# A change to a kernel

A Trainium2 kernel in raw Bass. Each change is traced through the code before it is run; then its result is given, and at the end why.

## The inputs

The reference program's inputs, by name, type and shape:

~~~text
x: float32 [2, 1024, 256]
ctx_1024: float32 [2, 77, 256]
mask_BxS2_bk0: bool [2, 77]
mask_Bx1xS2_if1: int32 [2, 1, 77]
L0_xattn_g1: float32 [256]
L0_xattn_b1: float32 [256]
L0_xattn_g2: float32 [256]
L0_xattn_b2: float32 [256]
L0_xattn_Wq: float32 [256, 1024]
L0_xattn_Wkv: float32 [256, 2048]
L0_xattn_Wout: float32 [1024, 256]
L0_ffn_gate_w: float32 [8, 256]
L0_ffn_expert_bias: float32 [8]
L0_ffn_w_up: float32 [8, 352, 256]
L0_ffn_w_down: float32 [8, 256, 352]
L0_ffn_shared_w_up: float32 [352, 256]
L0_ffn_shared_w_down: float32 [256, 352]
L1_xattn_Wq: float32 [256, 256]
L1_xattn_Wk: float32 [256, 256]
L1_xattn_Wv: float32 [256, 256]
L1_xattn_Wo: float32 [256, 256]
L1_ffn_w_gate: float32 [768, 256]
L1_ffn_w_up: float32 [768, 256]
L1_ffn_w_down: float32 [256, 768]
~~~

## The kernel

This version passes the check below. Parts that the changes do not touch are left out, as marked.

~~~python
from contextlib import ExitStack
import concourse.bass as bass
from concourse import mybir
ALU = mybir.AluOpType
ACT = mybir.ActivationFunctionType
AX = mybir.AxisListType
F32 = mybir.dt.float32
F32R = mybir.dt.float32r
BF16 = mybir.dt.bfloat16
I32 = mybir.dt.int32
U8 = mybir.dt.uint8
RMAX = bass.bass_isa.ReduceOp.max
ds = bass.ds
P = 128
B = 2
S = 1024
C = 77
CP = C + 1
D = 256
KT = D // P
NT = B * S // P
TB = 512
NTB = B * S // TB
EPS = 1e-5
MASKED = -1e30
class Alloc:
    def __init__(self, nc, stack, tag):
        self.nc, self.stack, self.tag = nc, stack, tag
        self.sems = []
        stack.callback(self.clear)
    def clear(self):
        if self.sems:
            self.nc.clear_and_free_semaphores(self.sems)
            self.nc.all_engine_barrier()
    def sb(self, name, shape, dt=F32):
        return self.stack.enter_context(self.nc.sbuf_tensor(f"{self.tag}_{name}", shape, dt))
    def ps(self, name, shape, dt=F32):
        return self.stack.enter_context(self.nc.psum_tensor(f"{self.tag}_{name}", shape, dt))
    def sem(self, name):
        self.sems.append(self.nc.alloc_semaphore(f"{self.tag}_{name}"))
# ... lines 41 to 50 stand in the diff
        def _(sp):
# ... lines 52 to 66 stand in the diff
        stats = al.sb("stats", [P, NT + B, 6])
        mv = al.sb("mv", [P, NT + B, 2])
        rstd = al.sb("rstd", [P, NT + B])
        eps = al.sb("eps", [P, 1])
        ptr = [al.ps(f"ptr{i}", [P, KT, 2 * P]) for i in range(4)]
        eps_set = al.sem("eps_set")
        stats_done = al.sem("stats_done")
        var_done = al.sem("var_done")
# ... lines 75 to 84 stand in the diff
        if twice:
            ctx_dram, ctx_h, ctx_l, par_dram = twice
            c_in = al.sb("c_in", [P, B, D])
            cn = al.sb("cn", [P, B, D])
            par = al.sb("par", [P, 4, KT])
# ... lines 90 to 185 stand in the diff
                                            y[:, 2 * g + i, k * P:(k + 1) * P], ident[:, :])
                last.then_inc(turned, 1)
# ... lines 188 to 203 stand in the diff
        v_act = al.sem("v_act")
        v_dve = al.sem("v_dve")
        stored = [al.sem(f"stored{i}") for i in range(2)]
        block = stack.enter_context(nc.Block())
# ... lines 208 to 214 stand in the diff
                    sp.wait_ge(v_dve, g * 2 + (i + 1 + 2))
                    sp.dma_start(v_dram[ds(g * 2 + i, 1), :, :].rearrange("o p n -> (o p) n"),
                                 vs[i][:, :]).then_inc(stored[i], 16)
            for b in range(B):
                sp.wait_ge(v_act, NT + b + 1 + 2)
                sp.wait_ge(v_dve, NT + b + 1 + 2)
                sp.dma_start(v_dram[NT + b, 0:C, :], vs[b][0:C, :]).then_inc(stored[b], 16)
            for i in range(2):
                sp.wait_ge(stored[i], 16 * (TILES // 2))
        @block.vector
        def _(dve):
            dve.sem_inc(v_dve, 2)
            dve.wait_ge(w_in, 16)
            nc.vector.tensor_copy(wh[:, :, :], raw[:, :, :]).then_inc(w_split, 1)
            dve.wait_ge(w_split, 1)
            nc.vector.tensor_tensor(wl[:, :, :], raw[:, :, :], f32(wh[:, :, :]), ALU.subtract).then_inc(w_split, 1)
            def leave(g, first):
                for i in range(2):
                    dve.wait_ge(mm_done, g * 2 + (i + 1 + 1))
                    if not first:
                        dve.wait_ge(stored[i], g * 16)
                    nc.vector.tensor_copy(vs[i][:, 0:TB], pv[i][0][:, :]).then_inc(v_dve, 1)
            leave(0, True)
            with dve.Fori(1, NT // 2) as g:
                leave(g, False)
            for b in range(B):
                dve.wait_ge(mm_done, NT + b + 1 + 1)
                dve.wait_ge(stored[b], NT // 2 * 16)
                nc.vector.tensor_copy(vs[b][0:C, 0:TB], pv[b][0][0:C, :]).then_inc(v_dve, 1)
        @block.scalar
        def _(act):
            act.sem_inc(v_act, 2)
            def move(g, first):
                for i in range(2):
                    act.wait_ge(mm_done, g * 2 + 1)
                    col = (g * 2 + i) * P
                    nc.scalar.activation(zs[i][:, 0, :, :], f32(yh[:, :, :])[:, :, ds(col, P)], ACT.Copy)
                    nc.scalar.activation(zs[i][:, 1, :, :], f32(yl[:, :, :])[:, :, ds(col, P)], ACT.Copy).then_inc(z_ready, 1)
                for i in range(2):
                    act.wait_ge(mm_done, g * 2 + (i + 1 + 1))
                    if not first:
                        act.wait_ge(stored[i], g * 16)
                    nc.scalar.activation(vs[i][:, TB:2 * TB], pv[i][1][:, :], ACT.Copy).then_inc(v_act, 1)
            move(0, True)
            with act.Fori(1, NT // 2) as g:
                move(g, False)
            for b in range(B):
                act.wait_ge(mm_done, NT + b + 1 + 1)
                act.wait_ge(stored[b], NT // 2 * 16)
                nc.scalar.activation(vs[b][0:C, TB:2 * TB], pv[b][1][0:C, :], ACT.Copy).then_inc(v_act, 1)
        @block.tensor
        def _(pe):
            pe.sem_inc(mm_done, 1)
            pe.wait_ge(w_split, 2)
            def tile(i, rows, high, low):
                for n in range(2):
                    cols = slice(n * TB, (n + 1) * TB)
# ... lines 272 to 284 left out
            for b in range(B):
                tile(b, C, lambda k: ctx_h[:, k, b, 0:C], lambda k: ctx_l[:, k, b, 0:C])
UNITS = 4
PAIRS = H0 // 2
PSLOTS = 6
NORM_STEP = 4
SIDE_BANKS = 3
def side_jobs(j):
# ... lines 293 to 295 left out
    if j % 2:
        return [m[0:2], m[2:5], m[5:6] + sum_, m[6:8], m[8:10], m[10:13], m[13:16] + context, turn + q, out]
# ... lines 298 to 304 stand in the diff
    first_job = [sum(len(s) for u in plan[:j] for s in u) for j in range(UNITS)]
    prologue = ([("k", 0), ("k", 1), ("k", 2), ("q", 0), ("q", 1)] + [("max", i) for i in range(16)]
                + [("cmax", 0), ("cmax", 1), ("turn", 0)])
    PRO = len(prologue)
    on_dve = [sum(kind != "sum" for kind, _ in flat[:n]) for n in range(JOBS + 1)]
    DVE_JOBS = on_dve[JOBS]
    sums = [n for n, (kind, _) in enumerate(flat) if kind == "sum"]
    SPLITS = sum(kind in "qk" for kind, _ in flat)
    PRO_SPLITS = sum(kind in "qk" for kind, _ in prologue)
    splits = [("q" if kind == "q" else "k") for kind, _ in prologue + flat if kind in "qk"]
# ... lines 315 to 319 left out
    def user_before(n):
        back = next(m for m in range(1, JOBS) if ((n - m) % JOBS) % SIDE_BANKS == n % SIDE_BANKS)
# ... lines 322 to 328 stand in the diff
        KW = S + CP
        q12 = [[al.sb(f"q{s}{h}", [P, 2, TB], F32R) for h in range(2)] for s in range(2)]
        q1, q2 = ([[t[:, n, :] for t in slot] for slot in q12] for n in range(2))
# ... lines 332 to 347 left out
        mrow = al.sb("mrow", [1, B, 4, CP], F32R)
        mcol = al.sb("mcol", [P, B])
# ... lines 350 to 356 stand in the diff
        init_dve = al.sem("init_dve")
        wh_done = al.sem("wh_done")
# ... lines 359 to 373 left out
        block = stack.enter_context(nc.Block())
        HALF = slice(0, DH)
        LOWER = slice(DH, P)
# ... lines 377 to 386 stand in the diff
                rows = v_dram[b * (NKT - 1):(b + 1) * (NKT - 1), :, ds(pair * P, P)]
                sp.dma_start(v[b][:, 0:NKT - 1, :], rows.rearrange("t p n -> p t n")).then_inc(v_in[b], 16)
                sp.dma_start(v[b][0:C, NKT - 1, :], v_dram[NT + b, 0:C, ds(pair * P, P)]).then_inc(v_in[b], 16)
            def row_of_maxima(n, slot):
                sp.wait_ge(side_done, n + 1)
                for h in range(2):
                    sp.dma_start(f32(q2[slot][h][DH:DH + 1, :]).rearrange("o (t p) -> o t p", p=P),
                                 f32(maxrow[4 * h:4 * h + 4, :])).then_inc(row_in, 16)
            def move(kind, i, highs, n, slot, kslot):
                w = CP if (kind, i) == ("k", 2) else TB
                cols = slice(i * TB, i * TB + w)
                sp.wait_ge(high_done, highs)
                for h in range(2):
                    src = f32(stage[slot][rows_of[h], 0, 0:w])
                    if kind == "q":
                        sp.dma_start(f32(q12[i % 2][h][HALF, :, :]),
                                     src.unsqueeze(1).to_broadcast([DH, 2, TB])).then_inc(moved[slot], 16)
                    else:
                        for half in (HALF, LOWER):
                            sp.dma_start(f32(k1[kslot][h][half, cols]), src).then_inc(moved[slot], 16)
                sp.wait_ge(side_done, n)
                for h in range(2):
                    src = f32(stage[slot][rows_of[h], 1, 0:w])
                    dst = q1[i % 2][h][LOWER, :] if kind == "q" else k2[kslot][h][HALF, cols]
                    sp.dma_start(f32(dst), src).then_inc(moved[slot], 16)
            load_values(0, 0)
            load_values(1, 0)
            sp.dma_start(wo[:, 1:PAIRS + 1, :], wout.rearrange("(n p) d -> p n d", p=P)).then_inc(wo_in, 16)
# ... lines 415 to 575 left out
            def normalise(units):
                dve.wait_ge(sum_done, units + 1)
                dve.wait_ge(o_copied, units + 1)
                nc.vector.tensor_tensor(o_norm[:, :], o_raw[:, :], o_inv[:, :], ALU.mult).then_inc(norm_done, 1)
# ... lines 580 to 742 left out
E = 8
HID = 352
# ... lines 745 to 768 stand in the diff
        biased = al.sb("biased", [P, NT, E])
        best = al.sb("best", [P, NT])
        tied = al.sb("tied", [P, NT, E])
        first = al.sb("first", [P, NT])
        hot = [al.sb(f"hot{i}", [P, NT, E]) for i in range(2)]
        weight = al.sb("weight", [P, NT, E])
        wrow = al.sb("wrow", [P, B * S], F32R)
        routed = [al.sb(f"routed{i}", [P, KT, TB], BF16) for i in range(2)]
        hidden = [al.sb(f"hidden{i}", [P, HT, TB], BF16) for i in range(2)]
        s_hidden = al.sb("s_hidden", [P, HT, TB])
        pg = [al.ps(f"pg{i}", [P, TB]) for i in range(4)]
# ... lines 780 to 786 stand in the diff
        turned = al.sem("turned")
        exp_done = al.sem("exp_done")
# ... lines 789 to 800 left out
        relu_done = al.sem("relu_done")
        sq_done = al.sem("sq_done")
# ... lines 803 to 822 stand in the diff
            nc.gpsimd.memset(f32(wrow[:, :]), 0.0).then_inc(cast_down, 1)
            pool.wait_ge(down_in, 16 * HT)
            for i in range(HT):
                nc.gpsimd.tensor_copy(down[0:HR[i], i, :, :], down_raw[0:HR[i], i, :, :]).then_inc(cast_down, 1)
        @block.scalar
        def _(act):
            act.sem_inc(relu_done, 1)
            for i in range(NTB):
                act.wait_ge(logit_ready, i + 1)
                nc.scalar.activation(logits[:, i * TB:(i + 1) * TB], pg[i][0:E, :], ACT.Copy).then_inc(logit_done, 1)
            act.wait_ge(turned, 1)
            nc.scalar.activation(score[:, :, :], pt[:, :, :], ACT.Exp, scale=-1.0).then_inc(exp_done, 1)
            act.wait_ge(up_in, 16 * KT)
            for k in range(KT):
                nc.scalar.activation(up[:, k, :, :], up_raw[:, k, :, :], ACT.Copy).then_inc(cast_up, 1)
            for i in range(NTB):
                act.wait_ge(wturned, i + 1)
                nc.scalar.activation(wrow[0:E, i * TB:(i + 1) * TB], pg[i][0:E, :], ACT.Copy).then_inc(w_high, 1)
            with act.Fori(0, NTB) as tb:
                for pos in range(E + 1):
                    e = pos - 1
                    for i in range(HT):
                        act.wait_ge(up_ready, tb * ((E + 1) * HT) + (pos * HT + i + 1 + 1))
                        if i == 0:
                            act.wait_ge(down_done, tb * (E + 1) + (max(e, 0) + 1))
                        dst = s_hidden if pos == 0 else hidden[e % 2]
                        nc.scalar.activation(dst[0:HR[i], i, :], pup[i][0:HR[i], :], ACT.Relu).then_inc(relu_done, 1)
        @block.vector
        def _(dve):
# ... lines 852 to 918 left out
        def _(pe):
# ... lines 920 to 946 left out
            def upward(tb, pos):
                if pos:
                    pe.wait_ge(in_ready, tb * E + (pos + 1))
                for i in range(HT):
                    cols = slice(i * P, i * P + HR[i])
# ... lines 952 to 984 left out
HG = 4
HM = P // DK
# ... lines 987 to 1002 stand in the diff
        ones = al.sb("ones", [1, P], F32R)
        kt = al.sb("kt", [P, 2, B, C])
        vt = al.sb("vt", [P, 2, B, C])
        kb = al.sb("kb", [P, B, 2, HM, C])
        vb = al.sb("vb", [P, B, 2, HM, C])
        vw = al.sb("vw", [P, B, H1, D])
        vwt = al.sb("vwt", [P, B, NC, D])
        qt = al.sb("qt", [P, 2, S])
# ... lines 1011 to 1013 left out
        prt = [al.sb(f"prt{i}", [P, NC, P]) for i in range(2)]
# ... lines 1015 to 1021 stand in the diff
        vb_done = al.sem("vb_done")
# ... lines 1023 to 1032 left out
        turned = al.sem("turned")
# ... lines 1034 to 1036 left out
        block = stack.enter_context(nc.Block())
        TILES = S // P
# ... lines 1039 to 1049 stand in the diff
            sp.wait_ge(vw_out, 16 * B)
            for b in range(B):
                full = (NC - 1) * P
                sp.dma_start(vwt[:, b, 0:NC - 1, :], vw_dram[b, 0:full, :].rearrange("(c p) d -> p c d", p=P)).then_inc(vw_back, 16)
                sp.dma_start(vwt[0:LAST_C, b, NC - 1, :], vw_dram[b, full:HC, :]).then_inc(vw_back, 16)
        @block.gpsimd
        def _(pool):
            pool.sem_inc(norm_done, 1)
            with pool.Fori(0, B) as b:
                for i in range(TILES):
                    n = b * TILES + i
                    p = pr[i % 2]
                    pool.wait_ge(inv_done, n + 1)
                    nc.gpsimd.tensor_tensor(p[:, :, :], p[:, :, :],
                                            tot[i % 2][:, :].unsqueeze(2).to_broadcast([P, H1, C]),
                                            ALU.mult).then_inc(norm_done, 1)
        @block.scalar
        def _(act):
            act.sem_inc(prt_done, 1)
            act.wait_ge(ct_turned, 1)
            nc.scalar.activation(ct[:, :, :, :], ps[:, 0, 0:KT * B * C].rearrange("p (k b c) -> p k b c", k=KT, b=B),
                                 ACT.Copy).then_inc(ct_done, 1)
            for i in range(4):
                dst = (kt, vt)[i // 2]
                act.wait_ge(kv_ready, i + 1)
                nc.scalar.activation(dst[:, i % 2, :, :], ps[:, i, 0:B * C].rearrange("p (b c) -> p b c", b=B),
                                     ACT.Copy).then_inc(kv_done, 1)
            for n in range(B * H1):
                act.wait_ge(vw_ready, n + 1)
                nc.scalar.activation(vw[0:C, n // H1, n % H1, :], ptr[0:C, n % 3, 0:2, :].rearrange("p a b -> p (a b)"),
                                     ACT.Copy).then_inc(vw_done, 1)
            with act.Fori(0, B) as b:
                for i in range(4):
                    act.wait_ge(q_ready, b * 4 + i + 1)
                    nc.scalar.activation(qt[:, i // 2, (i % 2) * TB:(i % 2 + 1) * TB], ps[:, i, :], ACT.Copy,
                                         scale=0.25).then_inc(q_done, 1)
# ... lines 1086 to 1226 left out
FT = FF // P
# ... lines 1228 to 1233 left out
def quantised_ffn_phase(nc, w_gate, w_up, w_down, yt, xh, xl, x, ident, out):
    with ExitStack() as stack:
        al = Alloc(nc, stack, "ffn")
# ... lines 1237 to 1246 left out
        scale = al.sb("scale", [P, 5])
        inv = al.sb("inv", [P, 5])
        magic = al.sb("magic", [P, 1])
        raw = [gate[:, 0, 0:FT * D].rearrange("p (t d) -> p t d", t=FT),
               gate[:, 1, 0:FT * D].rearrange("p (t d) -> p t d", t=FT),
               gate[:, 2, 0:FT * D].rearrange("p (t d) -> p t d", t=FT)]
        tmp = [upv[:, i, 0:FT * D].rearrange("p (t d) -> p t d", t=FT) for i in range(3)]
        pm = [al.ps(f"pm{i}", [P, TB]) for i in range(8)]
        w_in = al.sem("w_in")
# ... lines 1256 to 1279 left out
        y_done = al.sem("y_done")
        stored = al.sem("stored")
        block = stack.enter_context(nc.Block())
        X, G, U, GS, O = range(5)
        CHUNKS = 3
        CW = FT * B * S // (NTB * CHUNKS)
        gate_flat = gate[:, :, :].rearrange("p t n -> p (t n)")
        sig = yt[:, :, :].rearrange("p k n -> p (k n)").rearrange("p (s w) -> p s w", w=CW)
        @block.sync
        def _(sp):
            for i, w in enumerate((w_gate, w_up)):
                sp.dma_start(raw[i], w.rearrange("(t p) d -> p t d", p=P)).then_inc(w_in, 16)
            sp.dma_start(raw[2].rearrange("p t d -> p (t d)").rearrange("p (t f) -> p t f", t=KT),
                         w_down.rearrange("(t p) f -> p t f", p=P)).then_inc(w_in, 16)
            for b in range(B):
                dst = out[b].rearrange("(h t p) d -> h p t d", p=P, h=2)
                for h in range(2):
                    n = 2 * b + h
                    sp.wait_ge(y_done, 2 * (n + 1))
                    sp.dma_start(dst[h], x[:, 4 * n:4 * n + 4, :]).then_inc(stored, 16)
            sp.wait_ge(stored, 64)
        @block.gpsimd
        def _(pool):
            def over_partitions(n):
                pool.wait_ge(peaks, n + 1)
                nc.gpsimd.partition_all_reduce(scale[:, n:n + 1], peak1[:, n:n + 1], P, RMAX).then_inc(peak_all, 1)
            pool.sem_inc(p_done, CHUNKS)
            over_partitions(X)
            over_partitions(G)
            with pool.Fori(0, NTB) as tb:
                for i in range(CHUNKS):
                    pool.wait_ge(sg_int, tb * CHUNKS + (i + 1))
                    part = gate_flat[:, ds((tb * CHUNKS + i) * CW, CW)]
                    nc.gpsimd.tensor_tensor(part, part, sig[:, i, :], ALU.mult).then_inc(p_done, 1)
            for n in (U, GS, O):
                over_partitions(n)
        @block.scalar
        def _(act):
            act.sem_inc(up_out, FT)
            done = 0
            for n, (dst, count) in enumerate(((wt_h[0], 3), (wt_h[1], 3), (wd, 3))):
                for i in range(count):
                    done += 1
                    act.wait_ge(w_turned, done)
                    src = pm[(done - 1) % 8]
                    if n < 2:
                        for k in range(KT):
                            last = nc.scalar.activation(dst[:, k, i * 2 * P:(i + 1) * 2 * P],
                                                        src[:, k * 2 * P:(k + 1) * 2 * P], ACT.Copy)
                    else:
                        last = nc.scalar.activation(dst[:, 2 * i:2 * i + 2, :].rearrange("p t d -> p (t d)"),
# ... lines 1331 to 1353 stand in the diff
                rounded(0)
                leave(upv, NTB * FT, tb, 4)
                rounded(1)
                sigmoid(0)
                leave(upv, NTB * FT, tb, 5)
# ... lines 1359 to 1362 left out
            for t in range(FT + 1):
                if t < FT:
                    nc.scalar.activation(upv[:, t, :], upv[:, t, :], ACT.Identity, bias=magic[:, :],
                                         scale=inv[:, U:U + 1]).then_inc(u_round, 1)
                if t:
                    act.wait_ge(scaled, GS + 1)
                    nc.scalar.activation(gate[:, t - 1, :], gate[:, t - 1, :], ACT.Identity, bias=magic[:, :],
                                         scale=inv[:, GS:GS + 1]).then_inc(p_round, 1)
            act.wait_ge(scaled, O + 1)
            for n in range(NTB):
                cols = slice(n * TB, (n + 1) * TB)
                nc.scalar.activation(gate[:, :, cols], gate[:, :, cols], ACT.Identity, bias=magic[:, :],
                                     scale=inv[:, O:O + 1]).then_inc(o_round, 1)
        @block.vector
        def _(dve):
# ... lines 1378 to 1488 left out
        def _(pe):
            done = 0
            for n in range(3):
                pe.wait_ge(w_quant, n + 1)
                for i in range(3):
# ... lines 1494 to 1496 left out
                    for a in range(2):
                        for b in range(2):
                            if n < 2:
                                src, at = tmp[n][:, 2 * i + b, a * P:(a + 1) * P], (a * 2 + b) * P
                            else:
                                flat = tmp[2].rearrange("p t d -> p (t d)").rearrange("p (t f) -> p t f", t=KT)
                                f = 2 * i + a
                                src, at = flat[:, b, f * P:(f + 1) * P], (a * 2 + b) * P
# ... lines 1505 to 1510 left out
            for n in range(2):
                with pe.Fori(0, NTB) as tb:
                    for t in range(FT):
                        pe.wait_ge(up_out, tb * FT + (n * NTB * FT + t + 1))
# ... lines 1515 to 1520 left out
            pe.wait_ge(up_out, 2 * NTB * FT + FT)
            for n in range(NTB):
                pe.wait_ge(o_int, n + 1)
                for i in range(2):
                    if 2 * n + i >= 4:
                        pe.wait_ge(y_done, 2 * n + i - 3)
                    bank = pm[(2 * n + i) % 4]
                    for a in range(2):
                        tile = 2 * i + a
                        for f in range(FT):
                            at = n * TB + tile * P
                            last = pe.matmul(bank[:, a * D:(a + 1) * D], gate[:, f, at:at + P], wd[:, f, :],
                                             start=(a == 0 and f == 0), stop=(f == FT - 1), skip_group_check=True)
                    last.then_inc(y_ready, 1)
def cross_attention_and_experts_twice(nc, a, out):
    v_dram = nc.dram_tensor("v_scratch", (NT + B, P, INNER), F32, kind="Internal").ap()
    vw_dram = nc.dram_tensor("vw_scratch", (B, HC, D), F32, kind="Internal").ap()
    with ExitStack() as stack:
        al = Alloc(nc, stack, "res")
        x = al.sb("x", [P, NT, D])
# ... lines 1541 to 1564 stand in the diff
    import concourse.bacc as _bacc
    from concourse import mybir as _mybir
    from concourse.bass_utils import run_bass_kernel_spmd as _run
    g = {k: _np.ascontiguousarray(v) for k, v in inputs.items()}
    mask = g["mask_BxS2_bk0"]
    rank = _np.ascontiguousarray(_np.broadcast_to(_np.arange(E, 0, -1, dtype=_np.float32), (P, E)))
    pick = _np.zeros((P, E, P), _np.float32)
    head = _np.zeros((P, HM), _np.float32)
    for e in range(E):
        pick[e, e] = pick[LOW_ROW + e, e] = 1.0
    for h in range(HM):
# ... lines 1576 to 1600 left out
~~~

## The check

Each version is built for the chip and then run in the instruction-level simulator with its race detector on. The run must end, and the outputs must be finite and agree with the reference within bounds. A version can fail by a data race, a semaphore race, a deadlock, NaN or inf, wrong values, a read of memory that it has not written, or a refusal by the build. The simulator fills memory that was never written with NaN and refuses most reads of bytes that still belong to an earlier tile. The race detector takes semaphore waits and drains, with what follows from them, as order. Queue order serves between TensorE's matmuls and transposes, except in the row-tile case below; on another engine it does not order a compute instruction's write after an earlier compute instruction's read, whatever the distance. It also counts as data races, when nothing orders them, two engines on one PSUM bank and 32-partition quadrant, reads included; two matmuls from different row tiles of one tiling mode into one bank and quadrant; and two Pool instructions in which different Q7 cores both read or both write the same 16 partitions, the cores being counted from each operand's start partition. A wait on an engine's compute instruction covers its earlier compute instructions. Most reads of SBUF or PSUM bytes last written under another tensor's name are refused, padding included.

## Change 1, to the kernel above

~~~diff
--- before.py
+++ after.py
@@ -41,10 +41,9 @@
         return self.sems[-1]
 def f32(ap):
     return ap.bitcast(F32)
-def load_phase(nc, x_dram, x, ident):
+def load_phase(nc, x_dram, x, x_in, ident):
     with ExitStack() as stack:
         al = Alloc(nc, stack, "load")
-        x_in = al.sem("x_in")
         ident_zero = al.sem("ident_zero")
         block = stack.enter_context(nc.Block())
         @block.sync
@@ -52,15 +51,14 @@
             for b in range(B):
                 n = NT // B
                 sp.dma_start(x[:, b * n:(b + 1) * n, :],
-                             x_dram[b].rearrange("(t p) d -> p t d", p=P)).then_inc(x_in, 16)
-            sp.wait_ge(x_in, 32)
+                             x_dram[b].rearrange("(t p) d -> p t d", p=P)).then_inc(x_in[b], 16)
         @block.gpsimd
         def _(pool):
             nc.gpsimd.memset(ident[:, :], 0.0).then_inc(ident_zero, 1)
             pool.wait_ge(ident_zero, 1)
             nc.gpsimd.affine_select(out=ident[:, :], in_=ident[:, :], compare_op=ALU.not_equal, fill=1.0,
                                     base=0, pattern=[[-1, P]], channel_multiplier=1)
-def norm_phase(nc, tag, x, ident, yt, yh, yl, twice=None):
+def norm_phase(nc, tag, x, ident, yt, yh, yl, prefetch, x_in=None, twice=None):
     with ExitStack() as stack:
         al = Alloc(nc, stack, tag)
         y = al.sb("y", [P, NT, D])
@@ -75,10 +73,12 @@
         std_done = al.sem("std_done")
         rstd_done = al.sem("rstd_done")
         y_done = al.sem("y_done")
+        z_done = al.sem("z_done")
         turned = al.sem("turned")
         yt_done = al.sem("yt_done")
         yh_done = al.sem("yh_done")
         par_in = al.sem("par_in")
+        c_ready = al.sem("c_ready")
         cpad = al.sem("cpad")
         cturned = al.sem("cturned")
         ct_done = al.sem("ct_done")
@@ -90,96 +90,133 @@
             ct = al.sb("ct", [P, KT, B, CP])
             pct = al.ps("pct", [P, KT, B, CP])
         block = stack.enter_context(nc.Block())
-        rounds = 2 if twice else 1
-        G = NT // 2
-        if twice:
-            @block.sync
-            def _(sp):
+        GT = 4
+        GROUPS = NT // GT
+        BANKS = NT // 2
+        @block.sync
+        def _(sp):
+            if twice:
                 sp.dma_start(par[:, :, :], par_dram).then_inc(par_in, 16)
                 sp.dma_start(c_in[0:C, :, :], ctx_dram.rearrange("b s d -> s b d")).then_inc(par_in, 16)
+            for dst, src, sem in prefetch:
+                sp.dma_start(dst, src).then_inc(sem, 16)
+            if twice:
                 sp.wait_ge(par_in, 32)
         @block.vector
         def _(dve):
             nc.vector.memset(eps[:, :], EPS).then_inc(eps_set, 1)
-            def moments(src, rows, n, first, count, done):
-                with dve.Fori(0, count) as t:
-                    nc.vector.bn_stats(stats[0:rows, ds(t + first, 1), :], src[0:rows, ds(t, 1), :]).then_inc(stats_done, 1)
-                dve.wait_ge(stats_done, done + count)
-                for t in range(first, first + count):
-                    nc.vector.bn_aggr(mv[0:rows, t, :], stats[0:rows, t, :]).then_inc(var_done, 1)
-                dve.wait_ge(std_done, n)
-                r = rstd[0:rows, first:first + count]
-                nc.vector.reciprocal(r, r).then_inc(rstd_done, 1)
-                dve.wait_ge(rstd_done, n)
-            def normalise(dst, src, rows, first, count):
-                with dve.Fori(0, count) as t:
-                    nc.vector.tensor_scalar(dst[0:rows, ds(t, 1), :], src[0:rows, ds(t, 1), :],
-                                            mv[0:rows, ds(t + first, 1), 0:1], rstd[0:rows, ds(t + first, 1)],
-                                            ALU.subtract, ALU.mult).then_inc(y_done, 1)
-            moments(x, P, 1, 0, NT, 0)
-            normalise(y, x, P, 0, NT)
+            tiles = rounds = 0
+            def moments(src, rows, slot, first, count):
+                nonlocal tiles
+                for t in range(count):
+                    nc.vector.bn_stats(stats[0:rows, slot + t, :], src[0:rows, first + t, :]).then_inc(stats_done, 1)
+                tiles += count
+                dve.wait_ge(stats_done, tiles)
+                for t in range(slot, slot + count):
+                    last = nc.vector.bn_aggr(mv[0:rows, t, :], stats[0:rows, t, :])
+                last.then_inc(var_done, 1)
+            def normalise(dst, src, rows, slot, first, count, done):
+                nonlocal rounds
+                rounds += 1
+                dve.wait_ge(std_done, rounds)
+                part = rstd[0:rows, slot:slot + count]
+                nc.vector.reciprocal(part, part).then_inc(rstd_done, 1)
+                dve.wait_ge(rstd_done, rounds)
+                for t in range(count):
+                    nc.vector.tensor_scalar(dst[0:rows, first + t, :], src[0:rows, first + t, :],
+                                            mv[0:rows, slot + t, 0:1], rstd[0:rows, slot + t:slot + t + 1],
+                                            ALU.subtract, ALU.mult).then_inc(done, 1)
+            def low(bank):
+                dve.wait_ge(yh_done, bank + 1)
+                cols = slice(bank * 2 * P, (bank + 1) * 2 * P)
+                nc.vector.tensor_tensor(yl[:, :, cols], yt[:, :, cols], f32(yh[:, :, cols]), ALU.subtract)
+            if x_in:
+                dve.wait_ge(x_in[0], 16)
+            moments(x, P, 0, 0, GT)
             if twice:
                 dve.wait_ge(par_in, 32)
-                moments(c_in, C, 2, NT, B, NT)
-                normalise(cn, c_in, C, NT, B)
+                moments(c_in, C, NT, 0, B)
                 nc.vector.memset(ct[:, :, :, :], 0.0).then_inc(cpad, 1)
-                dve.wait_ge(y_done, NT)
-                moments(y, P, 3, 0, NT, NT + B)
-                normalise(y, y, P, 0, NT)
+            for g in range(GROUPS):
+                normalise(y, x, P, g * GT, g * GT, GT, y_done if twice else z_done)
+                if twice and g == 0:
+                    normalise(cn, c_in, C, NT, 0, B, c_ready)
+                if g + 1 < GROUPS:
+                    if x_in and (g + 1) * GT == NT // B:
+                        dve.wait_ge(x_in[1], 16)
+                    moments(x, P, (g + 1) * GT, (g + 1) * GT, GT)
+                if twice:
+                    dve.wait_ge(y_done, (g + 1) * GT)
+                    moments(y, P, g * GT, g * GT, GT)
+                    if yh is not None and g:
+                        low(2 * g - 2)
+                        low(2 * g - 1)
+                    normalise(y, y, P, g * GT, g * GT, GT, z_done)
+                elif yh is not None and g:
+                    low(2 * g - 2)
+                    low(2 * g - 1)
             if yh is not None:
-                with dve.Fori(0, G) as g:
-                    dve.wait_ge(yt_done, g * KT + KT)
-                    part = yt[:, :, ds(g * 2 * P, 2 * P)]
-                    nc.vector.tensor_copy(yh[:, :, ds(g * 2 * P, 2 * P)], part).then_inc(yh_done, 1)
-                    dve.wait_ge(yh_done, g + 1)
-                    nc.vector.tensor_tensor(yl[:, :, ds(g * 2 * P, 2 * P)], part,
-                                            f32(yh[:, :, :])[:, :, ds(g * 2 * P, 2 * P)], ALU.subtract)
+                low(BANKS - 2)
+                low(BANKS - 1)
             if twice:
                 dve.wait_ge(ct_done, KT)
                 nc.vector.tensor_copy(ctx_h[:, :, :, :], ct[:, :, :, :]).then_inc(yh_done, 1)
-                dve.wait_ge(yh_done, G + 1)
+                dve.wait_ge(yh_done, BANKS + 1)
                 nc.vector.tensor_tensor(ctx_l[:, :, :, :], ct[:, :, :, :], f32(ctx_h[:, :, :, :]), ALU.subtract)
         @block.scalar
         def _(act):
+            rounds = 0
+            def root(rows, slot, count):
+                nonlocal rounds
+                rounds += 1
+                act.wait_ge(var_done, rounds)
+                nc.scalar.activation(rstd[0:rows, slot:slot + count], mv[0:rows, slot:slot + count, 1], ACT.Sqrt,
+                                     bias=eps[0:rows, :]).then_inc(std_done, 1)
+            def leave(bank):
+                act.wait_ge(turned, bank + 1)
+                cols = slice(bank * 2 * P, (bank + 1) * 2 * P)
+                for dst in (yt, yh):
+                    if dst is None:
+                        continue
+                    if twice:
+                        for k in range(KT):
+                            last = nc.scalar.activation(dst[:, k, cols], ptr[bank % 4][:, k, :], ACT.Identity,
+                                                        bias=par[:, 3, k:k + 1], scale=par[:, 2, k:k + 1])
+                    else:
+                        last = nc.scalar.activation(dst[:, :, cols], ptr[bank % 4][:, :, :], ACT.Copy)
+                    last.then_inc(yt_done if dst is yt else yh_done, 1)
             act.wait_ge(eps_set, 1)
-            act.wait_ge(var_done, NT)
-            nc.scalar.activation(rstd[:, 0:NT], mv[:, 0:NT, 1], ACT.Sqrt, bias=eps[:, :]).then_inc(std_done, 1)
+            root(P, 0, GT)
             if twice:
-                act.wait_ge(var_done, NT + B)
-                nc.scalar.activation(rstd[0:C, NT:NT + B], mv[0:C, NT:NT + B, 1], ACT.Sqrt,
-                                     bias=eps[0:C, :]).then_inc(std_done, 1)
-                act.wait_ge(var_done, NT + B + NT)
-                nc.scalar.activation(rstd[:, 0:NT], mv[:, 0:NT, 1], ACT.Sqrt, bias=eps[:, :]).then_inc(std_done, 1)
                 act.wait_ge(par_in, 32)
-                act.wait_ge(cturned, 1)
-                act.wait_ge(cpad, 1)
-                for k in range(KT):
-                    nc.scalar.activation(ct[:, k, :, 0:C], pct[:, k, :, 0:C], ACT.Identity,
-                                         bias=par[:, 1, k:k + 1], scale=par[:, 0, k:k + 1]).then_inc(ct_done, 1)
-            with act.Fori(0, G // 4) as q:
-                for i in range(4):
-                    act.wait_ge(turned, q * 4 + i + 1)
-                    for k in range(KT):
-                        dst = yt[:, k:k + 1, ds((q * 4 + i) * 2 * P, 2 * P)]
-                        if twice:
-                            nc.scalar.activation(dst, ptr[i][:, k:k + 1, :], ACT.Identity,
-                                                 bias=par[:, 3, k:k + 1], scale=par[:, 2, k:k + 1]).then_inc(yt_done, 1)
-                        else:
-                            nc.scalar.activation(dst, ptr[i][:, k:k + 1, :], ACT.Copy).then_inc(yt_done, 1)
+                root(C, NT, B)
+            for g in range(GROUPS):
+                if g + 1 < GROUPS:
+                    root(P, (g + 1) * GT, GT)
+                if twice:
+                    root(P, g * GT, GT)
+                    if g == 0:
+                        act.wait_ge(cturned, 1)
+                        act.wait_ge(cpad, 1)
+                        for k in range(KT):
+                            nc.scalar.activation(ct[:, k, :, 0:C], pct[:, k, :, 0:C], ACT.Identity,
+                                                 bias=par[:, 1, k:k + 1], scale=par[:, 0, k:k + 1]).then_inc(ct_done, 1)
+                leave(2 * g)
+                leave(2 * g + 1)
         @block.tensor
         def _(pe):
-            base = 0
             if twice:
-                pe.wait_ge(y_done, NT + B)
+                pe.wait_ge(c_ready, B)
                 for b in range(B):
                     for k in range(KT):
                         last = pe.transpose(pct[:, k, b, 0:C], cn[0:C, b, k * P:(k + 1) * P], ident[0:C, 0:C])
                 last.then_inc(cturned, 1)
-                base = NT + B
-            for g in range(G):
-                pe.wait_ge(y_done, base + 2 * g + 2)
+            for g in range(BANKS):
+                pe.wait_ge(z_done, 2 * g + 2)
                 if g >= 4:
-                    pe.wait_ge(yt_done, (g - 3) * KT)
+                    pe.wait_ge(yt_done, g - 3)
+                    if yh is not None:
+                        pe.wait_ge(yh_done, g - 3)
                 for i in range(2):
                     for k in range(KT):
                         last = pe.transpose(ptr[g % 4][:, k, i * P:(i + 1) * P],
@@ -188,16 +225,14 @@
 H0, DH = 16, 64
 INNER = H0 * DH
 NKT = S // P + 1
-def value_phase(nc, wkv, yh, yl, ctx_h, ctx_l, v_dram):
+def value_phase(nc, raw, w_in, yh, yl, ctx_h, ctx_l, v_dram):
     with ExitStack() as stack:
         al = Alloc(nc, stack, "val")
-        raw = al.sb("raw", [P, KT, INNER])
         wh = al.sb("wh", [P, KT, INNER], F32R)
         wl = al.sb("wl", [P, KT, INNER], F32R)
         zs = [al.sb(f"zs{i}", [P, 2, KT, P], F32R) for i in range(2)]
         vs = [al.sb(f"vs{i}", [P, INNER]) for i in range(2)]
         pv = [[al.ps(f"pv{i}{n}", [P, TB]) for n in range(2)] for i in range(2)]
-        w_in = al.sem("w_in")
         w_split = al.sem("w_split")
         z_ready = al.sem("z_ready")
         mm_done = al.sem("mm_done")
@@ -208,7 +243,6 @@
         TILES = NT + B
         @block.sync
         def _(sp):
-            sp.dma_start(raw[:, :, :], wkv[:, INNER:2 * INNER].rearrange("(k p) n -> p k n", p=P)).then_inc(w_in, 16)
             with sp.Fori(0, NT // 2) as g:
                 for i in range(2):
                     sp.wait_ge(v_act, g * 2 + (i + 1 + 2))
@@ -298,7 +332,7 @@
     k = [("k", i) for i in range(3)]
     return [m[0:2], m[2:4] + k[0:1], m[4:6] + sum_, m[6:7] + k[1:2], m[7:10], m[10:13] + k[2:3],
             m[13:16] + context, turn + q, out]
-def attention_phase(nc, wq, wkv, wout, mask, mask_cols, yh, yl, ctx_h, ctx_l, v_dram, x, ident):
+def attention_phase(nc, wraw, par_in, wout, mask, mask_cols, yh, yl, ctx_h, ctx_l, v_dram, x, ident):
     plan = [side_jobs(j) for j in range(UNITS)]
     flat = [job for unit in plan for step in unit for job in step]
     JOBS = len(flat)
@@ -322,7 +356,6 @@
         return (n - back) % JOBS, int(n - back < 0)
     with ExitStack() as stack:
         al = Alloc(nc, stack, "att")
-        wraw = al.sb("wraw", [P, KT, 2, INNER + P])
         wh = al.sb("wh", [P, KT, 2, P], F32R)
         wl = al.sb("wl", [P, KT, 2, P], F32R)
         wo = al.sb("wo", [P, PAIRS + 1, D])
@@ -350,7 +383,6 @@
         sc = [al.ps(f"sc{i}", [P, 2, TB]) for i in range(2)]
         po = al.ps("po", [P, TB])
         side = [al.ps(f"side{i}", [P, TB]) for i in range(SIDE_BANKS)]
-        par_in = al.sem("par_in")
         wo_in = al.sem("wo_in")
         mask_in = al.sem("mask_in")
         init_pool = al.sem("init_pool")
@@ -377,10 +409,6 @@
         rows_of = (HALF, LOWER)
         @block.sync
         def _(sp):
-            for s, w in ((0, wq), (1, wkv)):
-                src = w[:, 0:INNER].rearrange("(k p) n -> p k n", p=P)
-                sp.dma_start(wraw[:, :, s, 0:INNER], src).then_inc(par_in, 16)
-                sp.dma_start(wraw[:, :, s, INNER:INNER + P], src[:, :, INNER - P:INNER]).then_inc(par_in, 16)
             sp.dma_start(mrow_u[:, :, :], mask.rearrange("(o b) s -> o b s", o=1)).then_inc(mask_in, 16)
             sp.dma_start(mcol_u[0:C, :], mask_cols).then_inc(mask_in, 16)
             def load_values(b, pair):
@@ -745,24 +773,38 @@
 HT = (HID + P - 1) // P
 HR = [min(P, HID - i * P) for i in range(HT)]
 LOW_ROW = 32
-def experts_phase(nc, gate_w, bias, w_up, w_down, s_up, s_down, rank_c, pick_c, yt, yh, yl, x, ident):
+def experts_inputs(al, gate_w, bias, w_up, w_down, s_up, s_down, rank_c, pick_c):
+    up_raw = al.sb("up_raw", [P, KT, E, HID])
+    down_raw = al.sb("down_raw", [P, HT, E, D])
+    sup_raw = al.sb("sup_raw", [P, KT, HID])
+    sdown = al.sb("sdown", [P, HT, D])
+    gate_raw = al.sb("gate_raw", [P, KT, E])
+    bias_row = al.sb("bias_row", [1, E])
+    rank = al.sb("rank", [P, E])
+    pick_raw = al.sb("pick_raw", [P, E, P])
+    gate_in, sh_in, up_in, down_in = (al.sem(n) for n in ("gate_in", "sh_in", "up_in", "down_in"))
+    transfers = [(gate_raw[:, :, :], gate_w.rearrange("(k p) e -> p k e", p=P), gate_in),
+                 (bias_row[:, :], bias.rearrange("(o e) -> o e", o=1), gate_in),
+                 (rank[:, :], rank_c, gate_in), (pick_raw[:, :, :], pick_c, gate_in),
+                 (sup_raw[:, :, :], s_up.rearrange("(k p) n -> p k n", p=P), sh_in)]
+    transfers += [(sdown[0:HR[i], i, :], s_down[i * P:i * P + HR[i], :], sh_in) for i in range(HT)]
+    transfers += [(up_raw[:, k, :, :], w_up[:, k * P:(k + 1) * P, :].rearrange("e p n -> p e n"), up_in)
+                  for k in range(KT)]
+    transfers += [(down_raw[0:HR[i], i, :, :], w_down[:, i * P:i * P + HR[i], :].rearrange("e p d -> p e d"), down_in)
+                  for i in range(HT)]
+    return (up_raw, down_raw, sup_raw, sdown, gate_raw, bias_row, rank, pick_raw,
+            gate_in, sh_in, up_in, down_in), transfers
+def experts_phase(nc, inputs, yt, yh, yl, x, ident):
+    (up_raw, down_raw, sup_raw, sdown, gate_raw, bias_row, rank, pick_raw, gate_in, sh_in, up_in, down_in) = inputs
     with ExitStack() as stack:
         al = Alloc(nc, stack, "moe")
-        up_raw = al.sb("up_raw", [P, KT, E, HID])
         up = al.sb("up", [P, KT, E, HID], BF16)
-        down_raw = al.sb("down_raw", [P, HT, E, D])
         down = al.sb("down", [P, HT, E, D], BF16)
-        sup_raw = al.sb("sup_raw", [P, KT, HID])
         sup_h = al.sb("sup_h", [P, KT, HID], F32R)
         sup_l = al.sb("sup_l", [P, KT, HID], F32R)
-        sdown = al.sb("sdown", [P, HT, D])
-        gate_raw = al.sb("gate_raw", [P, KT, E])
         gate_h = al.sb("gate_h", [P, KT, E], F32R)
         gate_l = al.sb("gate_l", [P, KT, E], F32R)
-        bias_row = al.sb("bias_row", [1, E])
         ones = al.sb("ones", [1, P])
-        rank = al.sb("rank", [P, E])
-        pick_raw = al.sb("pick_raw", [P, E, P])
         pick = al.sb("pick", [P, E, P], F32R)
         logits = al.sb("logits", [E, B * S])
         score = al.sb("score", [P, NT, E])
@@ -780,7 +822,6 @@
         pup = [al.ps(f"pup{i}", [P, TB]) for i in range(HT)]
         pt = al.ps("pt", [P, NT, E])
         pw, pout = pg[0:2], pg[2:4]
-        gate_in, sh_in, up_in, down_in = (al.sem(n) for n in ("gate_in", "sh_in", "up_in", "down_in"))
         gate_split = al.sem("gate_split")
         logit_ready = al.sem("logit_ready")
         logit_done = al.sem("logit_done")
@@ -803,20 +844,6 @@
         down_done = al.sem("down_done")
         x_done = al.sem("x_done")
         block = stack.enter_context(nc.Block())
-        @block.sync
-        def _(sp):
-            for dst, src in ((gate_raw[:, :, :], gate_w.rearrange("(k p) e -> p k e", p=P)),
-                             (bias_row[:, :], bias.rearrange("(o e) -> o e", o=1)),
-                             (rank[:, :], rank_c), (pick_raw[:, :, :], pick_c)):
-                sp.dma_start(dst, src).then_inc(gate_in, 16)
-            sp.dma_start(sup_raw[:, :, :], s_up.rearrange("(k p) n -> p k n", p=P)).then_inc(sh_in, 16)
-            for i in range(HT):
-                sp.dma_start(sdown[0:HR[i], i, :], s_down[i * P:i * P + HR[i], :]).then_inc(sh_in, 16)
-            for k in range(KT):
-                sp.dma_start(up_raw[:, k, :, :], w_up[:, k * P:(k + 1) * P, :].rearrange("e p n -> p e n")).then_inc(up_in, 16)
-            for i in range(HT):
-                sp.dma_start(down_raw[0:HR[i], i, :, :],
-                             w_down[:, i * P:i * P + HR[i], :].rearrange("e p d -> p e d")).then_inc(down_in, 16)
         @block.gpsimd
         def _(pool):
             nc.gpsimd.memset(ones[:, :], 1.0)
@@ -987,16 +1014,24 @@
 HC = H1 * C
 NC = (HC + P - 1) // P
 LAST_C = HC - (NC - 1) * P
-def narrow_attention_phase(nc, ctx_dram, mask, wq, wk, wv, wo, head_c, vw_dram, yh, yl, x, ident):
+def narrow_inputs(al, ctx_dram, mask, wq, wk, wv, wo, head_c):
+    c_in = al.sb("c_in", [P, B, D])
+    w_in = al.sb("w_in", [P, 4, KT, D])
+    head = al.sb("head", [P, HM])
+    mask_i = al.sb("mask_i", [1, B, C], I32)
+    par_in, ctx_in = al.sem("par_in"), al.sem("ctx_in")
+    transfers = [(c_in[0:C, :, :], ctx_dram.rearrange("b s d -> s b d"), ctx_in)]
+    transfers += [(w_in[:, i, :, :], w.rearrange("(k p) n -> p k n", p=P), par_in)
+                  for i, w in enumerate((wq, wk, wv, wo))]
+    transfers += [(head[:, :], head_c, par_in), (mask_i[:, :, :], mask.rearrange("b o s -> o b s"), par_in)]
+    return (c_in, w_in, head, mask_i, par_in, ctx_in), transfers
+def narrow_attention_phase(nc, inputs, vw_dram, yh, yl, x, ident):
+    c_in, w_in, head, mask_i, par_in, ctx_in = inputs
     with ExitStack() as stack:
         al = Alloc(nc, stack, "nar")
-        c_in = al.sb("c_in", [P, B, D])
         ct = al.sb("ct", [P, KT, B, C])
-        w_in = al.sb("w_in", [P, 4, KT, D])
         wq_h = al.sb("wq_h", [P, KT, D], F32R)
         wq_l = al.sb("wq_l", [P, KT, D], F32R)
-        head = al.sb("head", [P, HM])
-        mask_i = al.sb("mask_i", [1, B, C], I32)
         mask_f = al.sb("mask_f", [1, B, C])
         mrow = al.sb("mrow", [1, B, HG, C], F32R)
         ones_f = al.sb("ones_f", [1, P])
@@ -1015,7 +1050,6 @@
         ps = al.ps("ps", [P, 4, TB])
         ptr = al.ps("ptr", [P, 3, 4, P])
         po = al.ps("po", [P, TB])
-        par_in, ctx_in = al.sem("par_in"), al.sem("ctx_in")
         prep = al.sem("prep")
         ct_turned, ct_done = al.sem("ct_turned"), al.sem("ct_done")
         kv_ready, kv_done = al.sem("kv_ready"), al.sem("kv_done")
@@ -1039,11 +1073,6 @@
         LAG = 2
         @block.sync
         def _(sp):
-            sp.dma_start(c_in[0:C, :, :], ctx_dram.rearrange("b s d -> s b d")).then_inc(ctx_in, 16)
-            for i, w in enumerate((wq, wk, wv, wo)):
-                sp.dma_start(w_in[:, i, :, :], w.rearrange("(k p) n -> p k n", p=P)).then_inc(par_in, 16)
-            sp.dma_start(head[:, :], head_c).then_inc(par_in, 16)
-            sp.dma_start(mask_i[:, :, :], mask.rearrange("b o s -> o b s")).then_inc(par_in, 16)
             for b in range(B):
                 sp.wait_ge(vw_done, H1 * (b + 1))
                 sp.dma_start(vw_dram[b].rearrange("(h s) d -> s h d", s=C), vw[0:C, b, :, :]).then_inc(vw_out, 16)
@@ -1331,23 +1360,24 @@
                                                     src[:, :], ACT.Copy)
                     last.then_inc(w_high, 1)
             def leave(dst, base, tb, t):
+                cols = slice(tb * TB, (tb + 1) * TB) if isinstance(tb, int) else ds(tb * TB, TB)
                 act.wait_ge(up_ready, tb * FT + (base + t + 1))
-                nc.scalar.activation(dst[:, t:t + 1, ds(tb * TB, TB)], pm[t][:, :].unsqueeze(1), ACT.Copy,
+                nc.scalar.activation(dst[:, t:t + 1, cols], pm[t][:, :].unsqueeze(1), ACT.Copy,
                                      scale=scale[:, X:X + 1]).then_inc(up_out, 1)
             act.wait_ge(scaled, X + 1)
             with act.Fori(0, NTB) as tb:
                 for t in range(FT):
                     leave(gate, 0, tb, t)
-            with act.Fori(0, NTB) as tb:
+            for tb in range(NTB):
                 def rounded(i):
                     act.wait_ge(scaled, G + 1)
-                    part = gate_flat[:, ds((tb * CHUNKS + i) * CW, CW)]
+                    part = gate_flat[:, (tb * CHUNKS + i) * CW:(tb * CHUNKS + i + 1) * CW]
                     nc.scalar.activation(part, part, ACT.Identity, bias=magic[:, :],
                                          scale=inv[:, G:G + 1]).then_inc(g_round, 1)
                 def sigmoid(i):
                     act.wait_ge(g_int, tb * CHUNKS + (i + 1))
                     act.wait_ge(p_done, tb * CHUNKS + (i + 1))
-                    nc.scalar.activation(sig[:, i, :], gate_flat[:, ds((tb * CHUNKS + i) * CW, CW)], ACT.Sigmoid,
+                    nc.scalar.activation(sig[:, i, :], gate_flat[:, (tb * CHUNKS + i) * CW:(tb * CHUNKS + i + 1) * CW], ACT.Sigmoid,
                                          scale=scale[:, G:G + 1]).then_inc(sig_done, 1)
                 for t in range(4):
                     leave(upv, NTB * FT, tb, t)
@@ -1541,24 +1571,39 @@
         ident = al.sb("ident", [P, P])
         yh = al.sb("yh", [P, KT, B * S], F32R)
         yl = al.sb("yl", [P, KT, B * S], F32R)
-        load_phase(nc, a["x"], x, ident)
+        x_in = [al.sem(f"x_in{b}") for b in range(B)]
+        load_phase(nc, a["x"], x, x_in, ident)
         with ExitStack() as first:
             al = Alloc(nc, first, "ctx")
             ctx_h = al.sb("h", [P, KT, B, CP], F32R)
             ctx_l = al.sb("l", [P, KT, B, CP], F32R)
-            with nc.sbuf_tensor("yt0", [P, KT, B * S], F32) as yt:
-                norm_phase(nc, "n1", x, ident, yt, yh, yl, (a["ctx_1024"], ctx_h, ctx_l, a["norm_par"]))
-            value_phase(nc, a["L0_xattn_Wkv"], yh, yl, ctx_h, ctx_l, v_dram)
-            attention_phase(nc, a["L0_xattn_Wq"], a["L0_xattn_Wkv"], a["L0_xattn_Wout"], a["ctx_mask"],
+            wraw = al.sb("wraw", [P, KT, 2, INNER + P])
+            wv_in, wqk_in = al.sem("wv_in"), al.sem("wqk_in")
+            with nc.sbuf_tensor("wv_raw", [P, KT, INNER], F32) as wv_raw:
+                columns = a["L0_xattn_Wkv"].rearrange("(k p) n -> p k n", p=P)
+                transfers = [(wv_raw[:, :, :], columns[:, :, INNER:2 * INNER], wv_in)]
+                for s, w in enumerate((a["L0_xattn_Wq"].rearrange("(k p) n -> p k n", p=P), columns)):
+                    transfers += [(wraw[:, :, s, 0:INNER], w[:, :, 0:INNER], wqk_in),
+                                  (wraw[:, :, s, INNER:INNER + P], w[:, :, INNER - P:INNER], wqk_in)]
+                with nc.sbuf_tensor("yt0", [P, KT, B * S], F32) as yt:
+                    norm_phase(nc, "n1", x, ident, yt, yh, yl, transfers, x_in,
+                               (a["ctx_1024"], ctx_h, ctx_l, a["norm_par"]))
+                value_phase(nc, wv_raw, wv_in, yh, yl, ctx_h, ctx_l, v_dram)
+            attention_phase(nc, wraw, wqk_in, a["L0_xattn_Wout"], a["ctx_mask"],
                             a["ctx_mask_cols"], yh, yl, ctx_h, ctx_l, v_dram, x, ident)
         yt = stack.enter_context(nc.sbuf_tensor("yt", [P, KT, B * S], F32))
-        norm_phase(nc, "n2", x, ident, yt, yh, yl)
-        experts_phase(nc, a["gate_wT"], a["L0_ffn_expert_bias"], a["w_upT"], a["w_downT"], a["shared_upT"],
-                      a["shared_downT"], a["rank"], a["pick"], yt, yh, yl, x, ident)
-        norm_phase(nc, "n3", x, ident, yt, yh, yl)
-        narrow_attention_phase(nc, a["ctx_1024"], a["mask_Bx1xS2_if1"], a["WqT"], a["WkT"], a["WvT"], a["WoT"],
-                               a["head"], vw_dram, yh, yl, x, ident)
-        norm_phase(nc, "n4", x, ident, yt, None, None)
+        with ExitStack() as second:
+            narrow, narrow_transfers = narrow_inputs(Alloc(nc, second, "nin"), a["ctx_1024"], a["mask_Bx1xS2_if1"],
+                                                     a["WqT"], a["WkT"], a["WvT"], a["WoT"], a["head"])
+            with ExitStack() as moe:
+                experts, transfers = experts_inputs(
+                    Alloc(nc, moe, "ein"), a["gate_wT"], a["L0_ffn_expert_bias"], a["w_upT"], a["w_downT"],
+                    a["shared_upT"], a["shared_downT"], a["rank"], a["pick"])
+                norm_phase(nc, "n2", x, ident, yt, yh, yl, transfers + narrow_transfers)
+                experts_phase(nc, experts, yt, yh, yl, x, ident)
+            norm_phase(nc, "n3", x, ident, yt, yh, yl, [])
+            narrow_attention_phase(nc, narrow, vw_dram, yh, yl, x, ident)
+        norm_phase(nc, "n4", x, ident, yt, None, None, [])
         quantised_ffn_phase(nc, a["L1_ffn_w_gate"], a["L1_ffn_w_up"], a["L1_ffn_w_down"], yt, yh, yl, x, ident, out)
 def kernel(**inputs):
     import numpy as _np
~~~

### Trace

1. The diff in order.
- load_phase: `x_in` becomes two outside semaphores, one per batch half, and `sp.wait_ge(x_in, 32)` goes.
- norm_phase: adds `z_done` and `c_ready`, prefetch transfers on SP, and four groups of `GT = 4` tiles. DVE gets `moments`, `normalise` and `low`. ACT gets `root` and `leave`, and now also writes `yh`. PE waits on `z_done`, `yt_done`, `yh_done`.
- value_phase: `raw` and `w_in` come from outside.
- attention_phase: `wraw` and `par_in` come from outside.
- experts and narrow phases: inputs and semaphores move to `experts_inputs` and `narrow_inputs`.
- quantised phase: ACT's second `Fori` becomes a Python loop with static slices.
- top level: new scopes "nin", "ein", the tensor `wv_raw`, and the transfer lists.

2. Load. Is `x` read before it lands? Each half increments its own `x_in[b]` by 16. DVE waits `x_in[0]` for 16 before tiles 0..3, which also covers 4..7. With g = 1, (g + 1) * 4 = 8 = NT // B, so `dve.wait_ge(x_in[1], 16)` stands before tiles 8..11, and 12..15 come later. Each semaphore carries one DMA, so 16 means landed. In n1 only DVE reads `x`. Closed.

3. Statistics in n1, where `twice` is set. DVE's `moments` calls increment `var_done` once each:
- 1: x tiles 0..3, slots 0..3
- 2: context, slots 16..17
- in g = 0: 3: x tiles 4..7, slots 4..7
- in g = 0: 4: y tiles 0..3, slots 0..3
- g = 1: 5 is x 8..11, 6 is y 4..7. g = 2: 7 is x 12..15, 8 is y 8..11. g = 3: 9 is y 12..15.
`tiles` counts the stats: 4, 6, 10, 14, and the wait on `stats_done` matches each.

4. ACT's `root` calls, each waiting `var_done` for its own number and incrementing `std_done`: 1 is slots 0..3 (x), 2 is context. In g = 0, `root(P, (g + 1) * GT, GT)` is number 3, slots 4..7, then `root(P, g * GT, GT)` is number 4, slots 0..3 again (y). This order agrees with the DVE moments, so `mv` is ready for each root.

5. Does `normalise` wait for its own root? Its `rounds` counts normalise calls, not moments. Trip g = 0:
- `normalise(y, x, ...)`: rounds = 1, waits `std_done` 1, slots 0..3. Right.
- `normalise(cn, ...)`: rounds = 2, waits 2. Right.
- `moments(x, ...)` for tiles 4..7, then wait `y_done` 4, then `moments(y, ...)` for slots 0..3.
- `normalise(y, y, ...)`: rounds = 3, waits `std_done` 3, slots 0..3.
But increment 3 belongs to slots 4..7. The root of slots 0..3 for y is increment 4.

6. Can another line supply that order? After `moments(y, ...)` at g = 0, `low` is skipped because g is 0. DVE goes straight to `dve.wait_ge(std_done, 3)` and then `nc.vector.reciprocal(part, part)` on `rstd[:, 0:4]`. ACT's fourth root waits `var_done` 4 and writes `rstd[:, 0:4]`. Its wait puts it after DVE's last `bn_aggr`, but the reciprocal comes after that `bn_aggr` too. Nothing leads from root 4 to the reciprocal, nor from the reciprocal to root 4. `rstd_done` is waited on by DVE alone in the printed code. Two engines read and write the same 16 bytes per partition without order.

7. Timing agrees with this. Root 3 needs only `var_done` 3, reached before `moments(y)`, so `std_done` 3 can be met by the time DVE gets there. Root 4 can start only at the fourth `var_done`. The reciprocal may then invert the old reciprocals, with root 4 overwriting them around it. The values would be finite and wrong, but the conflict is a race first.

8. Other trips. g = 1: x round 4 needs root 3, enough; y round 5 needs root 6, short. g = 2: x round 6 needs root 5, y round 7 needs root 8, short. g = 3: x round 8 needs root 7, y round 9 needs root 9, right. Totals are nine and nine, so no hang follows. Without `twice` roots and rounds run 1..4 alike, so n2, n3 and n4 are sound here.

9. Reuse of `mv`, `stats`, `y`. The second bn_stats on slots 0..3 follows the waits on `std_done` 1 and `y_done` 4, which cover the first `bn_aggr` and the tensor_scalars. Root 1's read of `mv` is covered by `std_done` 1. In-place `y` follows the `stats_done` wait after its bn_stats. Closed.

10. PSUM. Each `ptr` is 2 * 256 * 4 = 2048 bytes, one bank. At bank g >= 4, PE waits `yt_done` g - 3 and, where `yh` exists, `yh_done` g - 3: bank 4 waits for ACT's leave of bank 0. Each `leave` increments each semaphore once, on the last k. Only ACT reads `ptr`. `low(bank)` waits `yh_done` bank + 1, and the `yt` leave comes earlier on ACT, so it is covered. The context copy is increment 9 of `yh_done`, and `low(7)` waits 8 first. Fine.

11. Prefetch. value_phase still waits `w_in` 16 for one transfer. `wqk_in` receives four transfers, as before. The experts' and narrow counts are unchanged per semaphore. The buffers live past the norm phase under their own names. The consumers' waits in left-out lines are not printed.

12. Space in the experts phase: x, yh, yl, ident 49664; yt 16384; narrow about 10900; "ein" about 57200; printed "moe" tensors about 69900. That is some 204000 bytes against about 208 KiB, about 9 KB free. The build has room.

13. Quantised phase. With `tb` an int, the waits become constants with the same numbers and slices of the same width. The last `part` ends at 12 * CW, the end of `gate_flat`. Closed.

14. Weighing. The failure of step 6 lies in the first norm phase, early in the run, and no schedule orders the pair. Wrong values would come only at the end; no build refusal or hang shows. The forecast is that the race detector will report DVE's reciprocal against ACT's square root on `rstd[:, 0:4]`.

Verdict before the run: it fails with a data race (chance of passing: 3 in 100).

### Result

The version failed with a data race.

~~~text
RaceCondition: Single-core race (core 0)
WRITE(n1_rstd) without proper synchronization with prior op WRITE(n1_rstd) which is DVE instruction #39, but this WRITE is only synchronized with DVE instructions through #38.
Prior Instruction I-150 : DVE Reciprocal wait:S[n1_std_done]>=3 out=[dt.float32@n1_rstd_set:[[18, 128], [1, 4]]] in=[dt.float32@n1_rstd_set:[[18, 128], [1, 4]]]  update:S[n1_rstd_done]++1
Current Instruction I-278 : ACT Activation wait:S[n1_var_done]>=4 out=[dt.float32@n1_rstd_set:[[18, 128], [1, 4]]] in=[dt.float32@n1_mv_set+1:[[36, 128], [2, 4]], dt.float32@n1_eps_set:[[1, 128], [1, 1]], 1, 0] func=ActivationFunctionType.Sqrt  update:S[n1_std_done]++1
~~~

## Trying a fix

Steps 5 and 6 found this: DVE #39, the reciprocal waiting `std_done` 3, and ACT's square root waiting `var_done` 4 both write `n1_rstd` slots 0..3. Each normalise must wait for the number of its slot's latest moments; swapping roots would leave the numbering implicit.

~~~diff
--- before.py
+++ after.py
@@ -106,7 +106,8 @@
         def _(dve):
             nc.vector.memset(eps[:, :], EPS).then_inc(eps_set, 1)
-            tiles = rounds = 0
+            tiles = rounds = filled = 0
+            rooted = {}
             def moments(src, rows, slot, first, count):
-                nonlocal tiles
+                nonlocal tiles, filled
                 for t in range(count):
                     nc.vector.bn_stats(stats[0:rows, slot + t, :], src[0:rows, first + t, :]).then_inc(stats_done, 1)
@@ -116,8 +117,10 @@
                     last = nc.vector.bn_aggr(mv[0:rows, t, :], stats[0:rows, t, :])
                 last.then_inc(var_done, 1)
+                filled += 1
+                rooted[slot] = filled
             def normalise(dst, src, rows, slot, first, count, done):
                 nonlocal rounds
                 rounds += 1
-                dve.wait_ge(std_done, rounds)
+                dve.wait_ge(std_done, rooted[slot])
                 part = rstd[0:rows, slot:slot + count]
                 nc.vector.reciprocal(part, part).then_inc(rstd_done, 1)
~~~

The nine waits in n1 become 1, 2, 4, 3, 6, 5, 8, 7, 9, so each reciprocal follows its own root; `rstd_done` still counts normalise calls. ACT issues root 4 before `leave(0)`, and the later pairs likewise, so no circular wait arises. Without `twice` the waits stay 1 to 4. No space is added. The remaining risk is a second fault in later phases that the race hid, above all around the moved inputs and left-out waits. Chance of passing: 86 in 100.

The patched version passed the check.

The run confirms that with slot-matched waits the race is gone and the version passes the whole check; it was not run on a chip. The patch cures the fault: the order of `moments`, `root` and `normalise` calls is unchanged, and nothing of the change is given up. `rooted[slot]` stays right while no newer `moments` reuses a slot before its `normalise`, which holds here. No other printed place needs mending.

## Why change 1 failed

The deciding rule is in the Trainium skill, on the page "Trainium Architecture — The Big Picture": engines run in parallel and synchronize only through semaphores. A count therefore orders the reciprocal only behind the square roots that it includes.

Before the change, `moments` took its own round number `n` and held both `dve.wait_ge(std_done, n)` and the reciprocal. Each batch of statistics was finished before the next began, so 1, 2 and 3 named the right roots. A chip could be harmed: the reciprocal may act on the old contents, or the square root may overwrite it, giving a wrong normalisation (not run).

The trace in hindsight. The real cause was reached; steps 5 and 6 decided it. Step 8 concludes from equal totals alone that no hang follows; no hang does follow, but the inference also needs the order of the waits. Recounted: nine roots, nine rounds; short waits at y rounds 3, 5 and 7; 2048 bytes per `ptr`; about 204000 bytes of about 208 KiB. Step 11 leaves the consumers' waits to left-out lines, and step 12 adds only the printed tensors. The failing run settles that this phase builds and reaches the race. The patched version's pass settles, as far as the check goes, the doubts on prefetch, space, PSUM reuse and the quantised loop, whose lines the patch leaves alone.

To carry over. When a shared counting semaphore raised by one engine's compute instructions serves several pipelined rounds, list the producer's increments and the consumer's waits in issue order and check that each wait's number is at least that of the increment it needs; a larger number is safe too, as long as the producer's increments reach it and it closes no circle of waits. Equal totals do not show that each wait meets its own producer, and they exclude a hang only together with a look at the order of the waits.
